# A change to a kernel

A Trainium2 kernel in Tile. Each change is traced through the code before it is run; then its result is given, and at the end why.

## The inputs

The reference program's inputs, by name, type and shape:

~~~text
x: float32 [4, 256, 256]
ctx_512: float32 [4, 64, 64]
g_xattn: float32 [4]
g_ffn: float32 [4]
L0_xattn_Wq: float32 [2048, 256]
L0_xattn_w_kc_q: float32 [16, 128, 192]
L0_xattn_w_kc_kv: float32 [16, 128, 64]
L0_xattn_W_qr: float32 [16, 192, 64]
L0_xattn_W_kr: float32 [16, 64, 64]
L0_xattn_Wo: float32 [256, 2048]
L0_ffn_gate_w: float32 [16, 256]
L0_ffn_gate_b: float32 [16]
L0_ffn_w1: float32 [16, 176, 256]
L0_ffn_b1: float32 [16, 176]
L0_ffn_w2: float32 [16, 256, 176]
L0_ffn_b2: float32 [16, 256]
L0_ffn_w3: float32 [16, 176, 256]
L0_ffn_b3: float32 [16, 176]
L0_ffn_ws1: float32 [352, 256]
L0_ffn_bs1: float32 [352]
L0_ffn_ws2: float32 [256, 352]
L0_ffn_bs2: float32 [256]
L0_ffn_ws3: float32 [352, 256]
L0_ffn_bs3: float32 [352]
L1_xattn_Wq: float32 [2048, 256]
L1_xattn_w_kc_q: float32 [16, 128, 192]
L1_xattn_w_kc_kv: float32 [16, 128, 64]
L1_xattn_W_qr: float32 [16, 192, 64]
L1_xattn_W_kr: float32 [16, 64, 64]
L1_xattn_Wo: float32 [256, 2048]
L1_ffn_w1: float32 [1024, 256]
L1_ffn_b1: float32 [1024]
L1_ffn_w2: float32 [256, 1024]
L1_ffn_b2: float32 [256]
L2_xattn_Wq: float32 [256, 256]
L2_xattn_Wkv_expand: float32 [512, 64]
L2_xattn_Wout: float32 [256, 256]
L2_ffn_weight: float32 [256, 256]
L2_ffn_bias: float32 [256]
L3_xattn_Wq: float32 [256, 256]
L3_xattn_Wkv_expand: float32 [512, 64]
L3_xattn_Wout: float32 [256, 256]
L3_ffn_gate_w: float32 [256, 8]
L3_ffn_w_gate_up: float32 [8, 256, 1024]
L3_ffn_w_down: float32 [8, 512, 256]
L3_ffn_shared_gate_up: float32 [256, 1024]
L3_ffn_shared_down: float32 [512, 256]
~~~

## The kernel

This version passes the check below. Parts that the changes do not touch are left out, as marked.

~~~python
from contextlib import ExitStack
import numpy as np
import concourse.bass as bass
import concourse.tile as tile
from concourse import mybir
from concourse.masks import make_identity
from concourse._compat import with_exitstack
F32 = mybir.dt.float32
BF16 = mybir.dt.bfloat16
F16 = mybir.dt.float16
I32 = mybir.dt.int32
U32 = mybir.dt.uint32
AF = mybir.ActivationFunctionType
ALU = mybir.AluOpType
AX = mybir.AxisListType
P = 128
B, S, D = 4, 256, 256
T = B * S
NT = T // P
TH = 512
NG = T // TH
TPG = TH // P
L, DC = 64, 64
NH, DK, CQ, CQH, R = 16, 128, 192, 96, 64
NP = NH // 2
NQ = NH // 4
EPS = 1e-5
NEG = -1e30
LOWEST = -3e38
TAKEN = 3e38
ROUND = 12582912.0
# ... lines 32 to 36 left out
def _blocks(experts, keep):
    return (T * keep + experts * (P - 1)) // P
# ... lines 39 to 42 left out
BIG = E3 * W3
X0W = E0 * W0
HALF = 16384
EARLY3 = 4
HIDDEN = EARLY3 * W3
C_SLOTS = 3
FIXED = 2 * DC + 8 + 2 * E0 + E0 + 8 + 2 * E3 + 4 + NB0 + 8 + 2 * NT + 1 + L + 2 + 1
FIXED16 = P + NB0 + P + E0 * E0
@with_exitstack
def tile_flamingo(ctx: ExitStack, tc: tile.TileContext, a: dict, out: bass.AP):
    nc = tc.nc
    const = ctx.enter_context(tc.tile_pool(name="const", bufs=1))
    sb = ctx.enter_context(tc.tile_pool(name="sb", bufs=2))
    dram = ctx.enter_context(tc.tile_pool(name="dram", bufs=1, space=bass.MemoryType.DRAM))
    psum = ctx.enter_context(tc.tile_pool(name="psum", bufs=2, space=bass.MemoryType.PSUM))
    def ps_mm():
        return psum.tile([P, 512], F32, tag="mm", name="mm", bufs=4)
    def ps_wide():
        return psum.tile([P, 2, 512], F32, tag="wide", name="wide", bufs=2)
    def t4(shape, name, dtype=F32):
        return sb.tile(shape, dtype, tag="t4", name=name, bufs=6)
    def region(tag, cols, name):
        return sb.tile([P, cols], F32, tag=tag, name=name, bufs=1)
    class Carver:
        def __init__(self, *regions):
            self.left = list(regions)
# ... lines 69 to 81 left out
    def small(shape, name, bufs=3):
        return sb.tile(shape, F32, tag=name, name=name, bufs=bufs)
    kept: dict = {}
    copies = [0]
    def evacuate(dst, src):
        copies[0] += 1
        if copies[0] % 2:
            nc.scalar.copy(dst, src)
        else:
            nc.vector.tensor_copy(dst, src)
    stream = const.tile([P, NT, D], F32, tag="x", name="x")
    x = [stream[:, t, :] for t in range(NT)]
    big = const.tile([P, BIG], F32, tag="big", name="big")
    def load_x(t, engine):
        engine.dma_start(out=x[t], in_=a["x"][t * P : (t + 1) * P, :])
    for t in range(TPG):
        load_x(t, nc.scalar if t % 2 else nc.sync)
    ident = const.tile([P, P], F32, tag="ident", name="ident")
    make_identity(nc, ident)
    ones = const.tile([P, P], F32, tag="ones", name="ones")
    nc.gpsimd.memset(ones, 1.0)
    eps = const.tile([P, 1], F32, tag="eps", name="eps")
    nc.gpsimd.memset(eps, EPS)
    def output_bias(name, src):
        c = const.tile([P, D], F32, tag="b2", name=name)
        nc.gpsimd.dma_start(out=c[: src.shape[0]], in_=src)
        return c
    fixed = const.tile([P, FIXED], F32, tag="fixed", name="fixed")
    fixed16 = const.tile([P, FIXED16], F16, tag="fixed16", name="fixed16")
    left, left16 = [fixed], [fixed16]
    def take(n, pieces=left):
        cut, pieces[0] = pieces[0][:, :n], pieces[0][:, n:]
        return cut
# ... lines 115 to 130 left out
    before = take(P, left16)
    upto = take(E0 * E0, left16).rearrange("p (e f) -> p e f", e=E0)
    ones16 = const.tile([P, P], F16, tag="ones16", name="ones16")
    causal16 = const.tile([P, L], BF16, tag="causal16", name="causal16")
    ident16 = const.tile([P, P], BF16, tag="ident16", name="ident16")
    bias_0 = const.tile([96, 2 * F0], BF16, tag="bias_0", name="bias_0")
    shared_is = const.tile([96, 2], BF16, tag="shared_is", name="shared_is")
    bd_k = const.tile([P, B, P], F32, tag="bd_k", name="bd_k")
    ctxT = const.tile([DC, B, 2, L], F32, tag="ctxT", name="ctxT")
    tg = const.tile([P, 8], F32, tag="tg", name="tg")
    def whole(src, parts=P):
        def load(w):
            nc.sync.dma_start(out=w[:parts, : src.shape[1]], in_=src)
        return load
    def halves(src, n):
        def load(w):
            nc.sync.dma_start(
                out=w[:, : n * src.shape[1]].rearrange("p (c f) -> p c f", c=n),
                in_=src.rearrange("(c p) f -> p c f", p=P),
            )
        return load
    def head_attention(layer, quant):
        def load(w):
            nc.sync.dma_start(out=w[:, :1024], in_=a[f"L{layer}_q_out"])
            nc.sync.dma_start(out=w[:DC, 1024:1536], in_=a[f"L{layer}_kv"])
            if quant:
                nc.sync.dma_start(
                    out=w[:, 1536:2048].rearrange("p (c d) -> p c d", c=2),
                    in_=a["L2_weight"].rearrange("(c p) d -> p c d", p=P),
                )
        return load
# ... lines 162 to 171 left out
    at = [0, 0]
    def issue(upto=C_SLOTS):
        while at[0] < len(loads) and at[0] - at[1] < upto:
            name, load = loads[at[0]]
            w = sb.tile([P, 2048], F32, tag="C", name=f"w_{name}", bufs=C_SLOTS)
            load(w)
            loaded[name] = w
            at[0] += 1
    def used(name):
        del loaded[name]
        at[1] += 1
        issue()
    def load_experts0(lo, hi):
        w = big[:, lo * W0 : hi * W0].rearrange("p (e n) -> p e n", n=W0)
        for name, parts, at, n in (("w13", P, 0, W0U), ("w2", FC0, W0U, 2 * D)):
            nc.sync.dma_start(
                out=w[:parts, :, at : at + n],
                in_=a[f"L0_{name}"][:, lo * n : hi * n].rearrange("p (e n) -> p e n", n=n),
            )
    def load_experts3(lo, hi, after=None):
        for e in range(lo, hi):
            w = big[:, e * W3 : (e + 1) * W3]
            for name, at, n in (("w_gate_up", 0, 2), ("w_down", 4 * F3, 4)):
# ... lines 195 to 199 left out
                if after is not None:
                    tc.add_manual_dep(
# ... lines 202 to 222 left out
    context = sb.tile([P, 512], F32, tag="low", name="context", bufs=1)
    ctx2, kvr = (context[:, i * B * DC : (i + 1) * B * DC].rearrange("p (b d) -> p b d", b=B) for i in range(2))
    nc.sync.dma_start(out=ctx2.rearrange("p b d -> p (b d)"), in_=a["ctx"])
    b2_0 = const.tile([P, D], F32, tag="b2", name="b2_0")[:X0]
    nc.sync.dma_start(out=b2_0, in_=a["L0_b2"])
    def prepare():
# ... lines 229 to 244 left out
        ps = ps_mm()
# ... lines 246 to 249 left out
        ps = ps_mm()
# ... lines 251 to 254 left out
        bias_t = sb.tile([P, 512], F32, tag="low", name="bias_t", bufs=1)[:96, : 2 * F0]
# ... lines 256 to 275 left out
    sums0 = [dram.tile([T + P, D], F32, tag=f"sums0{i}", name=f"sums0{i}") for i in range(2)]
    sums3 = [dram.tile([T + P, D], F32, tag="sums3", name="sums3")]
    def zeroed(rows, zeros):
        nc.sync.dma_start(out=rows.rearrange("(p r) d -> p (r d)", p=P), in_=zeros[:, : rows.shape[0] * D // P])
    def tiled(rows, layer):
        order = "(p t) d -> p t d" if layer == 0 else "(t p) d -> p t d"
        return rows[:T].rearrange(order, t=NT)
    def keep_rows(sums, layer):
        for t in range(NT):
            nc.sync.dma_start(out=tiled(sums, layer)[:, t, :], in_=x[t])
    def layernorm(g, scalar=False):
        mv = small([P, TPG, 2], "mv")
        for i in range(TPG):
            st = small([P, 6], "st")
            nc.vector.bn_stats(st, x[g * TPG + i])
            nc.vector.bn_aggr(mv[:, i, :], st)
        rstd = small([P, TPG], "rstd")
        nc.scalar.activation(rstd, mv[:, :, 1], AF.Sqrt, bias=eps)
        nc.vector.reciprocal(rstd, rstd)
        xn = []
        if scalar:
            shift = small([P, TPG], "shift")
            nc.vector.scalar_tensor_tensor(shift, mv[:, :, 0], -1.0, rstd, ALU.mult, ALU.mult)
        for i in range(TPG):
            n = sb.tile([P, D], F32, tag="xn", name="xn", bufs=6)
            if scalar:
                nc.scalar.activation(n, x[g * TPG + i], AF.Identity, bias=shift[:, i : i + 1], scale=rstd[:, i : i + 1])
                xn.append(n)
                continue
            kept["normal"] = nc.vector.tensor_scalar(
                n, x[g * TPG + i], mv[:, i, 0:1], rstd[:, i : i + 1], ALU.subtract, ALU.mult
            )
            xn.append(n)
        return xn
    def transposed(tiles, dtype=F32):
        xT = sb.tile([P, 2, TH], dtype, tag="xT", name="xT", bufs=2)
        for c in range(2):
            ps = ps_mm()
            for i, n in enumerate(tiles):
                nc.tensor.transpose(ps[:, i * P : (i + 1) * P], n[:, c * P : (c + 1) * P], ident)
            evacuate(xT[:, c, :], ps)
        return xT
    def normalised():
        out = []
        for g in range(NG):
            xn = layernorm(g)
            out.append((transposed(xn), xn))
        return out
    def mm2(ps, w, xT):
        for c in range(2):
            nc.tensor.matmul(ps, w(c), xT[:, c, :], start=(c == 0), stop=(c == 1))
    def exponentials(e, src):
        groups, n = e.shape[1], e.shape[2]
        mx = sb.tile([P, 16], F32, tag="mx", name="mx", bufs=3)[:, :groups]
        nc.vector.tensor_reduce(mx, src, AX.X, ALU.max)
        nc.vector.tensor_tensor(e, src, mx.unsqueeze(2).to_broadcast([P, groups, n]), ALU.subtract)
        nc.scalar.activation(e, e, AF.Exp)
    def weights(e):
        groups, n = e.shape[1], e.shape[2]
        sm = sb.tile([P, 16], F32, tag="sm", name="sm", bufs=3)[:, :groups]
        nc.vector.tensor_reduce(sm, e, AX.X, ALU.add)
        nc.vector.reciprocal(sm, sm)
        nc.gpsimd.tensor_tensor(e, e, sm.unsqueeze(2).to_broadcast([P, groups, n]), ALU.mult)
    def softmax_inplace(e, src):
        exponentials(e, src)
        weights(e)
    def transposed_pairs(e):
        aT = t4([P, NP, P], "attnT")
        ev = e.rearrange("p h l -> p (h l)")
        for half in range(2):
            ps = ps_mm()
            for i in range(4):
                pr = half * 4 + i
                nc.tensor.transpose(ps[:, i * P : (i + 1) * P], ev[:, pr * P : (pr + 1) * P], ident)
            nc.scalar.copy(aT[:, half * 4 : half * 4 + 4, :].rearrange("p i t -> p (i t)"), ps)
        return aT
    def gated_add(t, ps, gate):
        nc.vector.scalar_tensor_tensor(x[t], ps, gate, x[t], ALU.mult, ALU.add)
    def in_flight(scores, attend, gate, beside=iter(())):
        made, outs = {}, {}
        for i in range(NT + 3):
            next(beside, None)
            if i < NT:
                made[i] = scores(i)
            if i >= 3:
                gated_add(i - 3, outs.pop(i - 3)[:, :D], gate)
            if 1 <= i <= NT:
                weights(made[i - 1])
            if 2 <= i < NT + 2:
                outs[i - 2] = attend(i - 2, made.pop(i - 2))
    def in_turn(n, first, second):
        pending = None
        for i in range(n):
            made = first(i)
            if pending is not None:
                second(i - 1, pending)
            pending = made
        second(n - 1, pending)
# ... lines 374 to 376 left out
        rest = wqk[:, 1024:1536].rearrange("p (f s d) -> p f s d", f=NQ, s=2)
        rT = w_rk0[:, : NP * CQ].rearrange("r (h q) -> r h q", h=NP)
        kT = w_rk0[:, NP * CQ :].rearrange("r (h d) -> r h d", h=NP)
        for f2 in range(NQ // 2):
# ... lines 381 to 448 left out
    def fold_output(w_kv, parts):
        wvo = sb.tile([P, NP, D], F32, tag="wvo", name="wvo", bufs=1)
# ... lines 451 to 472 left out
    def at_once(steps):
        while True:
            try:
                next(steps)
            except StopIteration as end:
                return end.value
    def streamed(name, cols, n):
        return [
            lambda i=i: (loaded[f"{name}{i}"][:, :cols], n, lambda: used(f"{name}{i}")) for i in range(2)
        ]
    def latents():
        t = big[:, HALF:].rearrange("p (g r t) -> p g r t", g=NG, r=NP)
        return [t[:, g] for g in range(NG)]
    def latent_attend(qcT, wvo, gate, swapped=False):
        vos: dict = {}
        def values(b):
            v = region(("wqk", "weff")[b % 2], 2048, "vo").rearrange("p (q j o) -> p q j o", q=4, j=2)
            for r in range(2):
# ... lines 491 to 521 left out
        def attend(t, e):
            aT, vo = transposed_pairs(e), vos[t // 2]
            ps = ps_mm()
            for s in range(NP):
                nc.tensor.matmul(ps[:, :D], aT[:, s, :], vo[:, s, :], start=(s == 0), stop=(s == NP - 1))
            return ps
        in_flight(scores, attend, gate)
    def attention0(gate):
# ... lines 530 to 594 left out
        def finished(f, g):
            for up, ps in enumerate(sums.pop((f, g))):
                last.append(nc.scalar.copy(qcT[g][:, 2 * f + up, :], ps))
# ... lines 598 to 622 left out
        tc.add_manual_dep(
# ... lines 624 to 628 left out
        wvo = at_once(output)
        for e in (0, 4, 8):
            load_experts0(e, e + 4)
        latent_attend(qcT, wvo, gate, swapped=True)
# ... lines 633 to 662 left out
        for j, ps in enumerate(pss):
# ... lines 664 to 683 left out
        wvo = yield from fold_output(loaded["L1_kv"][:, : NH * DC], streamed("L1_wo", 2048, NP))
        used("L1_kv")
        return weff, wvo
    def attention1(gate):
        weff, wvo = kept.pop("fold1")
        qcT = latents()
        xT = [transposed(layernorm(0))]
        for g in range(NG):
            for pr in range(NP):
                if g == 0 and pr == NP // 2:
                    xT.append(transposed(layernorm(1)))
                ps = ps_mm()
                mm2(ps, lambda c: weff[:, c, pr * P : (pr + 1) * P], xT[g])
                evacuate(qcT[g][:, pr, :], ps)
        latent_attend(qcT, wvo, gate)
    def keys_values(layer, kbd, vbd):
        kept[layer] = kbd, vbd = (
            kbd.rearrange("p (h b i l) -> p h b i l", h=2, b=B, i=4),
            vbd.rearrange("p (b r j d) -> p b r j d", b=B, r=NP, j=2),
        )
        w_kv = loaded[f"L{layer}"][:DC, 1024:1536]
        nc.gpsimd.memset(vbd, 0.0)
        yield
        for half in range(2):
            ps = ps_mm()
            kT = ps[:, : B * L].rearrange("p (b l) -> p b l", b=B)
            nc.tensor.matmul(kT, w_kv[:, half * P : (half + 1) * P], ctxT[:, :, 0, :], start=True, stop=True)
            if layer == 3:
                for i in range(4):
                    nc.scalar.mul(kbd[:, half, :, i, :], kT, which[:, i : i + 1])
                yield
                continue
            for b in range(B):
                nc.vector.tensor_tensor(
                    kbd[:, half, b],
                    kT[:, b : b + 1, :].to_broadcast([P, 4, L]),
                    which.unsqueeze(2).to_broadcast([P, 4, L]),
                    ALU.mult,
                )
        for b in range(B):
            ps = ps_mm()
            nc.tensor.matmul(
                ps[:, :D], ctxT[:, b].rearrange("d j l -> d (j l)"), w_kv[:, D : 2 * D], start=True, stop=True
            )
            psv = ps[:, :D].rearrange("p (r j d) -> p r j d", r=NP, j=2)
            for j in range(2):
                rows = slice(j * L, (j + 1) * L)
                if layer == 3:
                    nc.scalar.copy(vbd[rows, b, :, j, :], psv[rows, :, j, :])
                else:
                    evacuate(vbd[rows, b, :, j, :], psv[rows, :, j, :])
            yield
    def attention23(layer, gate, beside):
        kbd, vbd = kept.pop(layer)
        w = loaded[f"L{layer}"]
        w_q = w[:, :512].rearrange("p (c o) -> p c o", c=2)
        w_o = w[:, 512:1024].rearrange("p (c o) -> p c o", c=2)
        products, qT = [], []
        for g in range(NG):
            xT = transposed(layernorm(g, layer == 3))
            pss = [ps_mm() for _ in range(2)]
            for half, ps in enumerate(pss):
                mm2(ps, lambda c: w_q[:, c, half * P : (half + 1) * P], xT)
            products.append(pss)
        for pss in products:
            q = sb.tile([P, 2, TH], F32, tag="xT", name="qT", bufs=2)
            for half, ps in enumerate(pss):
                nc.scalar.mul(q[:, half, :], ps, 0.25)
            qT.append(q)
        def scores(t):
            g, i = divmod(t, TPG)
            ps = ps_wide()
            masked = t % 2 == 0
            if masked:
                for a in range(2):
                    nc.tensor.matmul(
                        ps[:, a, :].rearrange("p (h l) -> p h l", l=L),
                        ident16,
                        causal16.unsqueeze(1).to_broadcast([P, 8, L]),
                        start=True,
                        stop=False,
                    )
            for half in range(2):
# ... lines 767 to 776 left out
            src = ps.rearrange("p a (h l) -> p (a h) l", l=L)
            mx = small([P, NH], "mx")
            nc.vector.tensor_reduce(mx, src, AX.X, ALU.max)
            for a in range(2):
                nc.vector.tensor_tensor(
# ... lines 782 to 784 left out
                    .rearrange("p (f i) -> p f i", f=2)
                    .unsqueeze(3)
                    .to_broadcast([P, 2, 4, L]),
                    ALU.subtract,
                )
            nc.scalar.activation(e, e, AF.Exp)
            return e
        def attend(t, e):
# ... lines 793 to 800 left out
                    start=True,
                    stop=True,
                    tile_position=(0, r * 32),
                )
            cT = sb.tile([P, 2 * P], F32, tag="xn", name="ctxTok", bufs=6)
            nc.scalar.copy(cT, ps[:, : 2 * P])
            ps = ps_mm()
            for half in range(2):
                nc.tensor.matmul(
                    ps[:, :D], cT[:, half * P : (half + 1) * P], w_o[:, half, :], start=(half == 0), stop=(half == 1)
                )
            return ps
        in_flight(scores, attend, gate, beside)
        if layer == 3:
            used("L3")
    def keyed(layer, gate):
        beside = iter(())
        if layer == 2:
            values = region("wqk", 2048, "values")
            for _ in keys_values(2, region("weff", 2048, "kbd2"), values[:, :1024]):
                pass
            beside = keys_values(3, region("wvo", 2048, "kbd3"), values[:, 1024:])
        attention23(layer, gate, beside)
        for _ in beside:
            pass
    def chosen(xT, w, n, keep, bias, gate, extra, cut):
        lg = ps_mm()
        for t in range(NT):
            g, i = divmod(t, TPG)
            for c in range(2):
                nc.tensor.matmul(
                    lg[:, t * n : (t + 1) * n], xT[g][:, c, i * P : (i + 1) * P], w[:, c, :], start=(c == 0), stop=(c == 1)
                )
        probs = cut([P, NT, n])
        softmax_inplace(probs, lg[:, : NT * n].rearrange("p (t e) -> p t e", e=n))
        yield
        m = n + 8 - keep
        ranked = cut([P, NT, m])
        nc.vector.memset(ranked[:, :, n:], LOWEST)
        if bias is None:
            nc.vector.tensor_copy(ranked[:, :, :n], probs)
        else:
            nc.vector.tensor_tensor(
                ranked[:, :, :n], probs, bias.unsqueeze(1).to_broadcast([P, NT, n]), ALU.add
            )
        top = cut([P, NT, 8])
        for t in range(NT):
            nc.vector.max(top[:, t, :], ranked[:, t, :n])
        nc.vector.memset(top[:, :, keep:], LOWEST)
        taken = cut([P, NT, m])
        for t in range(NT):
            nc.vector.match_replace(
                out=taken[:, t, :], in_to_replace=top[:, t, :], in_values=ranked[:, t, :], imm_value=TAKEN
            )
        yield
        mask = cut([P, NT, n])
        nc.vector.tensor_tensor(mask, taken[:, :, :n], ranked[:, :, :n], ALU.not_equal)
        cw = sb.tile([P, NT, X0], F32, tag="cw", name="cw", bufs=1)[:, :, : n + extra]
        if extra:
            nc.gpsimd.memset(cw[:, :, n:], 1.0)
        nc.vector.tensor_tensor(cw[:, :, :n], mask, probs, ALU.mult)
        if bias is None:
            total = small([P, NT], "total", 1)
            nc.vector.tensor_reduce(total, top[:, :, :keep], AX.X, ALU.add)
            nc.vector.reciprocal(total, total)
            nc.vector.tensor_tensor(
                cw[:, :, :n], cw[:, :, :n], total.unsqueeze(2).to_broadcast([P, NT, n]), ALU.mult
            )
        gated = cut([P, NT, n])
        nc.vector.tensor_scalar(gated, cw[:, :, :n], gate, None, ALU.mult)
        yield
        return cw, gated, mask
    def placed(mask, n, keep, nb, stride, number, cut, keeping):
        order = [cut([P, NT, 8 + n]) for _ in range(2)]
        for o in order:
            nc.gpsimd.memset(o[:, :, :8], 0.0)
        nc.vector.tensor_copy(order[0][:, :, 8:], mask)
        m16 = cut([P, NT + 1, n], F16)
        nc.vector.memset(m16[:, NT, :], 0.0)
        nc.vector.tensor_copy(m16[:, :NT, :], mask)
        ps = ps_mm()
        pos_ps = ps[:, : (NT + 1) * n].rearrange("p (t e) -> p t e", e=n)
        nc.tensor.matmul(pos_ps, before, m16, start=True, stop=False)
        for j in range(1, NT + 1):
            nc.tensor.matmul(pos_ps[:, j:, :], ones16, m16[:, : NT + 1 - j, :], start=False, stop=(j == NT))
        step, at = 1, 0
        while step < n:
            a_, b_ = order[at], order[1 - at]
            nc.vector.tensor_tensor(b_[:, :, 8:], a_[:, :, 8:], a_[:, :, 8 - step : 8 - step + n], ALU.add)
            step, at = 2 * step, 1 - at
        rank = cut([P, NT, n])
        nc.vector.tensor_tensor(rank, order[at][:, :, 8:], mask, ALU.mult)
        yield
        pos = cut([P, NT + 1, n])
        nc.vector.tensor_copy(pos, pos_ps)
# ... lines 896 to 900 left out
        nc.vector.tensor_tensor(
            per[:, :, :8],
            pos[:, NT, :].unsqueeze(2).to_broadcast([P, n, 8]),
            full.unsqueeze(1).to_broadcast([P, n, 8]),
            ALU.is_gt,
        )
        nc.vector.tensor_reduce(nblocks, per[:, :, :8], AX.X, ALU.add)
        nc.vector.tensor_tensor(
            per, nblocks.unsqueeze(1).to_broadcast([P, n, n]), upto[:, :n, :n], ALU.mult
        )
        nc.vector.tensor_reduce(ends, per, AX.X, ALU.add)
        nc.vector.tensor_tensor(first, ends, nblocks, ALU.subtract)
        place_of = cut([P, NT, n])
        nc.vector.scalar_tensor_tensor(
            place_of, first.unsqueeze(1).to_broadcast([P, NT, n]), float(P), pos[:, :NT, :], ALU.mult, ALU.add
        )
        yield
        dest = cut([P, keep * NT])
        rank2, place2 = (v.rearrange("p t e -> p (t e)") for v in (rank, place_of))
        for k in range(keep):
            nc.vector.scalar_tensor_tensor(own[:, k, :], rank2, float(k + 1), place2, ALU.is_equal, ALU.mult)
        nc.vector.tensor_reduce(dest, own.rearrange("p k (t e) -> p (k t) e", e=n), AX.X, ALU.add)
        blk = cut([P, keep * NT])
        off = cut([P, keep * NT])
        nc.vector.tensor_scalar(blk, dest, (1.0 - P) / 2, 1.0 / P, ALU.add, ALU.mult)
        nc.vector.tensor_scalar(blk, blk, ROUND, None, ALU.add)
        nc.vector.tensor_scalar(blk, blk, ROUND, None, ALU.subtract)
# ... lines 928 to 931 left out
        ps = ps_mm()
# ... lines 933 to 958 left out
        offset = keeping([1, nb], I32)
# ... lines 960 to 971 left out
    def stored(normal, layer, n):
        xd = dram.tile([T, D + n], F32, tag=f"xd{layer}", name=f"xd{layer}")
        for g, xn in enumerate(normal):
            for i, n in enumerate(xn):
                t = g * TPG + i
                nc.sync.dma_start(out=tiled(xd, layer)[:, t, :D], in_=n)
        return xd
    def with_weights(xd, layer, gated):
        nc.sync.dma_start(out=tiled(xd, layer)[:, :, D:], in_=gated)
    class Experts:
        def __init__(self, route, xd, n, nb, stride, width, chunk, sums, w, bias, hTs, between):
            self.gather, self.scatter, self.expert, self.offset, self.used = route
            self.xd, self.experts, self.nb, self.stride = xd, n, nb, stride
            self.width, self.chunk, self.n = width, chunk, width // chunk
            self.sums, self.w, self.bias, self.hTs = sums, w, bias, hTs
            self.between = between
            self.ring = [sb.tile([P, 4, D], F32, tag="xT", name="ring", bufs=2) for _ in range(2)]
            self.weight: dict = {}
            self.xs: dict = {}
            self.at: dict = {}
            self.st: dict = {}
        def fetch(self, b):
            xs = sb.tile([P, D + self.experts], F32, tag="xn", name="xs", bufs=6)
            nc.gpsimd.indirect_dma_start(
                out=xs,
                out_offset=None,
                in_=self.xd,
                in_offset=bass.IndirectOffsetOnAxis(ap=self.gather[:, b : b + 1].bitcast(U32), axis=0),
            )
            self.xs[b] = xs
# ... lines 1002 to 1023 left out
        def up(self, b):
            st, r, n = self.st[b], self.at[b], self.width
            ps = ps_wide()
            s = st[:, D : D + n]
            if self.bias is not None:
                nc.tensor.matmul(
                    ps[:, 0, : 2 * n], self.bias[1][:, b : b + 1].to_broadcast([96, P]), self.bias[0], start=True, stop=False
                )
                for c in range(2):
                    nc.tensor.matmul(
                        ps[:, 0, : 2 * n],
                        st[:, c * P : (c + 1) * P],
                        self.w[:, bass.ds(r + c * 2 * n, 2 * n)],
                        start=False,
                        stop=(c == 1),
                    )
                gate, lin = ps[:, 0, :n], ps[:, 0, n : 2 * n]
            else:
                for c in range(2):
                    for k in range(2):
                        nc.tensor.matmul(
                            ps[:, k, :n],
                            st[:, c * P : (c + 1) * P],
                            self.w[:, bass.ds(r + (2 * c + k) * n, n)],
                            start=(c == 0),
                            stop=(c == 1),
                        )
                gate, lin = ps[:, 0, :n], ps[:, 1, :n]
            nc.scalar.activation(s, gate, AF.Silu)
            nc.vector.scalar_tensor_tensor(s, lin, self.weight.pop(b), s, ALU.mult, ALU.mult)
        def turn_hidden(self, b):
            st, f = self.st[b], self.chunk
            ps = ps_mm()
            for j in range(self.n):
                nc.tensor.transpose(ps[:f, j * P : (j + 1) * P], st[:, D + j * f : D + (j + 1) * f], ident)
            hT = self.hTs(st, b)
            nc.scalar.copy(hT, ps[:f, : self.n * P])
            self.st[b] = st, hT
        def down(self, b):
            (st, hT), r = self.st.pop(b), self.at.pop(b) + 4 * self.width
            ps = ps_mm()
            for j in range(self.n):
                nc.tensor.matmul(
                    ps[:, :D],
                    hT[:, j * P : (j + 1) * P],
                    self.w[: self.chunk, bass.ds(r + j * D, D)],
                    start=(j == 0),
                    stop=(j == self.n - 1),
                )
            y = self.ring[b // 4 % 2][:, b % 4, :]
            if b % 2:
                nc.vector.tensor_copy(y, ps[:, :D])
            else:
                nc.scalar.copy(y, ps[:, :D])
            nc.gpsimd.indirect_dma_start(
                out=self.sums[b % len(self.sums)],
                out_offset=bass.IndirectOffsetOnAxis(ap=self.scatter[:, b : b + 1].bitcast(U32), axis=0),
                in_=y,
                in_offset=None,
                compute_op=ALU.add,
            )
        def run(self, sure):
            self.blocks(0, sure, self.between)
            used = nc.values_load(self.used, min_val=0, max_val=self.nb)
            with tc.If(used > sure):
                self.blocks(sure, self.nb, lambda i: None)
# ... lines 1090 to 1104 left out
    def behind(later, sooner):
        tc.add_manual_dep(
            later.ins,
            sooner.ins.name,
            mybir.DependencyInfo(mybir.DependencyClass.NoSync, mybir.DependencyReason.DATA),
            reason="not sooner",
        )
    def in_three(n, first, second, third):
        for i in range(n + 2):
            for k, f in enumerate((first, second, third)):
                if 0 <= i - k < n:
                    f(i - k)
    def ffn0(gate):
# ... lines 1118 to 1123 left out
        def routing():
            cw, gated, mask = yield from chosen(xT, gate0, E0, K0, gate0_b, gate, 2, cut)
            route.append(cw)
            with_weights(xd, 0, gated)
            route.append((yield from placed(mask, E0, K0, NB0, W0, number0, cut, places)))
# ... lines 1129 to 1133 left out
        def up(t):
            g, i = divmod(t, TPG)
            ps = ps_wide()
            for j in range(2):
                nc.tensor.matmul(
                    ps[:, j, : 2 * F0], shared_is[:, j : j + 1].to_broadcast([96, P]), bias_0, start=True, stop=False
                )
            for c in range(2):
                for j in range(2):
                    nc.tensor.matmul(
                        ps[:, j, : 2 * F0], xT[g][:, c, i * P : (i + 1) * P], s13[:, j, c, :], start=False, stop=(c == 1)
                    )
            st = t4([P, 1024], "shared")
            s = st[:, : 2 * F0].rearrange("p (j f) -> p j f", j=2)
            nc.scalar.activation(s, ps[:, :, :F0], AF.Silu)
            nc.vector.tensor_tensor(s, ps[:, :, F0 : 2 * F0], s, ALU.mult)
            held[t] = st
            next(steps, None)
        def turn(t):
            ps = ps_mm()
            for j in range(4):
                nc.tensor.transpose(ps[:FC0, j * P : (j + 1) * P], held[t][:, j * FC0 : (j + 1) * FC0], ident)
            nc.scalar.copy(held[t][:FC0, 512:], ps[:FC0])
            next(steps, None)
        def down(t):
            hT = held.pop(t)[:FC0, 512:]
            ps = ps_mm()
            for j in range(4):
                nc.tensor.matmul(
                    ps[:, :D], hT[:, j * P : (j + 1) * P], s2[:, j // 2, j % 2, :], start=(j == 0), stop=False
                )
            pt = ps_mm()
            nc.tensor.transpose(pt[:X0, :P], route[0][:, t, :], ident)
            cwT = sb.tile([P, D], F32, tag="xn", name="cwT", bufs=6)[:X0, :P]
            nc.scalar.copy(cwT, pt[:X0, :P])
            nc.tensor.matmul(ps[:, :D], cwT, b2_0, start=False, stop=True)
            gated_add(t, ps[:, :D], gate)
        in_three(NT, up, turn, down)
        for _ in steps:
# ... lines 1173 to 1180 left out
        def hTs(st, b):
            return st[:FC0, 432:688]
# ... lines 1183 to 1185 left out
        def between(i):
            if i % 3 == 2 and not ended:
                try:
                    next(fold)
                except StopIteration as end:
                    ended.append(end.value)
            if i > 32 and ended:
                next(ternary, None)
        moe = Experts(placing, xd, E0, NB0, W0, F0, FC0, sums0, big[:, : E0 * W0], (bias_0, choice), hTs, between)
        moe.run(SURE0)
        kept["fold1"] = ended[0]
        for t in range(NT):
            if t % TPG == 0:
                tiles = slice(t, t + TPG)
                nc.sync.dma_start(out=stream[:, tiles, :], in_=tiled(sums0[0], 0)[:, tiles, :])
                more = t4([P, TPG, D], "more")
                nc.scalar.dma_start(out=more, in_=tiled(sums0[1], 0)[:, tiles, :])
            if t % 2 == 0:
                two, its = slice(t, t + 2), slice(t % TPG, t % TPG + 2)
                done = nc.vector.tensor_tensor(stream[:, two, :], stream[:, two, :], more[:, its, :], ALU.add)
        load_experts3(0, EARLY3, done)
        for _ in ternary:
            pass
    def ffn3(gate):
        normal = normalised()
        xT = [xt for xt, _ in normal]
        xd = stored([xn for _, xn in normal], 3, E3)
        cut = Carver(*(region(tag, 2048, "scratch3") for tag in ("weff", "wqk")))
        route: list = []
        def routing():
            _, gated, mask = yield from chosen(xT, gate3, E3, K3, None, gate, 0, cut)
            with_weights(xd, 3, gated)
            route.append((yield from placed(mask, E3, K3, NB3, W3, number3, cut, cut)))
        steps = routing()
        next(steps)
        gu = loaded["L3_sgu"].rearrange("p (c k n) -> p c k n", c=2, k=2)
        dn = loaded["L3_sd"][:, :1024].rearrange("p (f o) -> p f o", f=4)
        held: dict = {}
        def up(t):
            g, i = divmod(t, TPG)
            ps = ps_wide()
            for c in range(2):
                for k in range(2):
                    nc.tensor.matmul(
                        ps[:, k, :], xT[g][:, c, i * P : (i + 1) * P], gu[:, c, k, :], start=(c == 0), stop=(c == 1)
                    )
            st = t4([P, 1024], "shared")
            s = st[:, :F3]
            nc.scalar.activation(s, ps[:, 0, :], AF.Silu)
            nc.vector.tensor_tensor(s, ps[:, 1, :], s, ALU.mult)
            held[t] = st
            next(steps, None)
        def turn(t):
            ps = ps_mm()
            for j in range(4):
                nc.tensor.transpose(ps[:, j * P : (j + 1) * P], held[t][:, j * P : (j + 1) * P], ident)
            nc.scalar.copy(held[t][:, 512:], ps)
            next(steps, None)
        def down(t):
            hT = held.pop(t)[:, 512:]
            ps = ps_mm()
            for j in range(4):
                nc.tensor.matmul(ps[:, :D], hT[:, j * P : (j + 1) * P], dn[:, j, :], start=(j == 0), stop=(j == 3))
            gated_add(t, ps[:, :D], gate)
        in_three(NT, up, turn, down)
        for _ in steps:
            pass
        used("L3_sgu")
        used("L3_sd")
        keep_rows(sums3[0], 3)
        hidden = region("wvo", 2048, "hidden3")
        def hTs(st, b):
            return hidden[:, (b % 4) * 512 : (b % 4 + 1) * 512]
        moe = Experts(route[0], xd, E3, NB3, W3, F3, P, sums3, big, None, hTs, lambda i: None)
        moe.run(SURE3)
    def ternary(k):
        return loaded[f"L1_w{k}"][:, :1024].bitcast(BF16)
    def three_terms(terms, v, rest):
        nc.scalar.copy(terms[0], v)
        nc.gpsimd.tensor_tensor(rest, v, terms[0], ALU.subtract)
        nc.vector.tensor_copy(terms[1], rest)
        nc.vector.tensor_tensor(terms[2], rest, terms[1], ALU.subtract)
    def ternary1():
        n = D * 1024
        sums = small([P, 2], "sums", 1)
        for k in range(2):
            part = small([P, 16], "part", 2)
            for i in range(4):
                nc.vector.tensor_reduce(
                    part[:, i * 4 : (i + 1) * 4],
                    loaded[f"L1_w{k + 1}"][:, i * 512 : (i + 1) * 512].rearrange("p (a b) -> p a b", a=4),
                    AX.X,
                    ALU.add,
                    apply_absolute_value=True,
                )
                yield
            nc.vector.tensor_reduce(sums[:, k : k + 1], part, AX.X, ALU.add)
        ps = ps_mm()
        nc.tensor.matmul(ps[:, :2], ones, sums, start=True, stop=True)
        thr = small([P, 2], "thr", 1)
        nthr = small([P, 2], "nthr", 1)
        nc.vector.tensor_scalar(thr, ps[:, :2], 1.0 / n, 0.7, ALU.mult, ALU.mult)
        nc.vector.tensor_scalar(nthr, thr, -1.0, None, ALU.mult)
        for k in range(2):
            for i in range(4):
                v = loaded[f"L1_w{k + 1}"][:, i * 512 : (i + 1) * 512]
                low = sb.tile([P, 512], F32, tag="low", name="low", bufs=1)
                nc.vector.tensor_scalar(low, v, nthr[:, k : k + 1], None, ALU.is_le)
                nc.vector.scalar_tensor_tensor(
                    ternary(k + 1)[:, i * 512 : (i + 1) * 512], v, thr[:, k : k + 1], low, ALU.is_ge, ALU.subtract
                )
                yield
    def ffn1(gate):
        b2_1 = output_bias("b2_1", a["L1_b2"].partition_broadcast(P))
        w1 = ternary(1).rearrange("p (c f) -> p c f", c=2)
        w2 = ternary(2).rearrange("p (f o) -> p f o", f=8)
        hidden = big[:, HIDDEN:].bitcast(BF16).rearrange("p (g k f t) -> p g k f t", g=NG, k=3, f=8)
        def inputs(g):
            two = sb.tile([P, 2, 2, TH], BF16, tag="xT", name="xT", bufs=2)
            more = t4([P, 1024], "more")
            third = more[:, :512].bitcast(BF16).rearrange("p (c t) -> p c t", c=2)
            xn = layernorm(g)
            for c in range(2):
                ps = ps_mm()
                for i, n in enumerate(xn):
                    nc.tensor.transpose(ps[:, i * P : (i + 1) * P], n[:, c * P : (c + 1) * P], ident)
                rest = more[:, 512:]
                nc.scalar.copy(two[:, 0, c, :], ps)
                nc.vector.tensor_tensor(rest, ps, two[:, 0, c, :], ALU.subtract)
                nc.scalar.copy(two[:, 1, c, :], rest)
                nc.vector.tensor_tensor(third[:, c, :], rest, two[:, 1, c, :], ALU.subtract)
            return two[:, 0], two[:, 1], third
        xT = [inputs(0)]
        def up(g):
            for f2 in range(4):
                if g == 0 and f2 == 2:
                    xT.append(inputs(1))
                h = t4([P, 2, TH], "h")
                for j in range(2):
                    f = 2 * f2 + j
                    ps = ps_mm()
                    for k, term in enumerate(xT[g]):
                        for c in range(2):
                            nc.tensor.matmul(
                                ps,
                                w1[:, c, f * P : (f + 1) * P],
                                term[:, c, :],
                                start=(k == 0 and c == 0),
                                stop=(k == 2 and c == 1),
                            )
                    nc.scalar.activation(h[:, j, :], ps, AF.Gelu, bias=b1_1[:, f : f + 1])
                three_terms([hidden[:, g, k, 2 * f2 : 2 * f2 + 2, :] for k in range(3)], h, h)
            return hidden[:, g]
        def down(g, terms):
            for i in range(TPG):
                ps = ps_mm()
                for f in range(8):
                    for k in range(3):
                        nc.tensor.matmul(
                            ps[:, :D],
                            terms[:, k, f, i * P : (i + 1) * P],
                            w2[:, f, :],
                            start=(f == 0 and k == 0),
                            stop=(f == 7 and k == 2),
                        )
                y = sb.tile([P, D], F32, tag="xn", name="y", bufs=6)
                nc.vector.tensor_tensor(y, ps[:, :D], b2_1, ALU.add)
                gated_add(g * TPG + i, y, gate)
        in_turn(NG, up, down)
        used("L1_w1")
        used("L1_w2")
        load_experts3(EARLY3, E3)
    def weights2(gate):
        w = loaded["L2"][:, 1536:2048].rearrange("p (c d) -> p c d", c=2)
        ws = small([P, 2], "ws", 1)
        inv = small([P, 2], "wsi", 1)
        largest = nc.vector.tensor_reduce(ws, w, AX.X, ALU.max, apply_absolute_value=True)
        behind(largest, kept["normal"])
        nc.vector.tensor_scalar(ws, ws, 1e-8, 1.0 / 127.0, ALU.max, ALU.mult)
        nc.vector.reciprocal(inv, ws)
        wq = t4([P, 2, D], "wq")
        for c in range(2):
            q = wq[:, c, :]
            nc.vector.tensor_scalar(q, w[:, c, :], inv[:, c : c + 1], ROUND, ALU.mult, ALU.add)
            nc.vector.tensor_scalar(q, q, ROUND, 127.0, ALU.subtract, ALU.min)
            nc.vector.tensor_scalar(q, q, -128.0, ws[:, c : c + 1], ALU.max, ALU.mult)
        nc.vector.tensor_scalar(wq, wq, gate, None, ALU.mult)
        wqT = sb.tile([P, 768], F32, tag="hits", name="wqT", bufs=1)[:, :512].rearrange("p (d o) -> p d o", d=2)
        ps = ps_mm()
        for d in range(2):
            for c in range(2):
                nc.tensor.transpose(
                    ps[:, d * D + c * P : d * D + (c + 1) * P], wq[:, c, d * P : (d + 1) * P], ident
                )
        nc.scalar.copy(wqT.rearrange("p d o -> p (d o)"), ps)
        return wqT
    def ffn2(gate):
        bias_2 = output_bias("bias_2", a["L2_bias"].partition_broadcast(P))
        used("L2")
        wqT = kept.pop("weights2")
        nc.gpsimd.tensor_tensor(bias_2, bias_2, gate.to_broadcast([P, D]), ALU.mult)
        for g in range(NG):
            xn = layernorm(g, True)
            tiles = stream[:, g * TPG : (g + 1) * TPG, :]
            nc.gpsimd.tensor_tensor(tiles, tiles, bias_2.unsqueeze(1).to_broadcast([P, TPG, D]), ALU.add)
            xs = small([P, TPG], "xs")
            xi = small([P, TPG], "xi")
            for i, n in enumerate(xn):
                nc.vector.tensor_reduce(xs[:, i : i + 1], n, AX.X, ALU.max, apply_absolute_value=True)
            nc.vector.tensor_scalar(xs, xs, 1.0 / 127.0, 1e-12, ALU.mult, ALU.max)
            nc.vector.reciprocal(xi, xs)
            for i, n in enumerate(xn):
                nc.vector.tensor_scalar(n, n, xi[:, i : i + 1], 127.0, ALU.mult, ALU.min)
                nc.vector.tensor_scalar(n, n, ROUND, ROUND, ALU.add, ALU.subtract)
            xqT = transposed(xn)
            for i in range(TPG):
                ps = ps_mm()
                for d in range(2):
                    nc.tensor.matmul(
                        ps[:, :D], xqT[:, d, i * P : (i + 1) * P], wqT[:, d, :], start=(d == 0), stop=(d == 1)
                    )
                gated_add(g * TPG + i, ps[:, :D], xs[:, i : i + 1])
    steps = [
        attention0,
        ffn0,
        attention1,
        ffn1,
        lambda gate: keyed(2, gate),
        ffn2,
        lambda gate: keyed(3, gate),
        ffn3,
    ]
    for i, step in enumerate(steps):
        k = 4 * (i % 2) + i // 2
        if step is ffn1:
            kept["weights2"] = weights2(tg[:, 6:7])
        step(tg[:, k : k + 1])
    for i in range(4):
        rows = slice(i * T // 4, (i + 1) * T // 4)
        to, of = (v[rows].rearrange("(p r) d -> p (r d)", r=4) for v in (out, sums3[0]))
        engine = nc.scalar if i % 2 else nc.sync
        engine.dma_start(out=to, in_=of)
def _rope(length, dim):
    f32 = np.float32
    inv = f32(1.0) / np.power(f32(10000.0), np.arange(0, dim, 2, dtype=f32) / f32(dim))
    f = np.arange(length, dtype=f32)[:, None] * inv[None, :].astype(f32)
    return np.repeat(np.sin(f), 2, axis=-1), np.repeat(np.cos(f), 2, axis=-1)
def _halves(w):
    return w.reshape(2, P, -1).transpose(1, 0, 2).reshape(P, -1)
def _layout(i):
    a = {
        "x": i["x"].reshape(T, D),
        "ctx": np.tile(i["ctx_512"].transpose(1, 0, 2).reshape(L, -1), (2, 1)),
# ... lines 1439 to 1442 left out
    a["ropeq"] = np.stack([np.tile(ropeq[:64], (2, 1, 1, 1)), np.tile(ropeq[64:], (4, 1, 1, 1))], axis=1)
# ... lines 1444 to 1446 left out
    ropek = np.tile(np.stack([cos, sin], axis=1), (2, 1, 1))
    for n in (0, 1):
# ... lines 1449 to 1460 left out
        if n == 0:
# ... lines 1462 to 1464 left out
            a["L0_qk"] = np.concatenate([wq, kc], axis=2)
        else:
            a["L1_qr"] = w["W_qr"].reshape(NH, 2, CQH, R).transpose(2, 1, 0, 3).reshape(CQH, -1)
            kr = w["W_kr"].reshape(NP, 2, DC, R).transpose(1, 3, 0, 2).reshape(2 * R, -1)
# ... lines 1469 to 1483 left out
    a["L0_b13"] = np.tile(np.pad(np.concatenate([b1, b3], axis=1), ((0, 32 - X0), (0, 0))), (3, 1))
# ... lines 1485 to 1493 left out
    a["L2_weight"] = i["L2_ffn_weight"]
    a["L2_bias"] = i["L2_ffn_bias"]
    for k in ("w_gate_up", "w_down", "shared_gate_up", "shared_down"):
        a[f"L3_{k}"] = i[f"L3_ffn_{k}"]
    a["fixed"], a["fixed16"] = _fixed(i, ropek)
    return {k: np.ascontiguousarray(v) for k, v in a.items()}
def _fixed(i, ropek):
# ... lines 1501 to 1524 left out
    def beside(parts, dtype):
        parts = [p.reshape(P, -1) if p.ndim > 1 else np.tile(p, (P, 1)) for p in parts]
        return np.concatenate(parts, axis=1).astype(dtype)
    return beside(wide, np.float32), beside(narrow, np.float16)
def kernel(**inputs):
# ... lines 1530 to 1534 left out
    aps = {
        k[3:]: nc.dram_tensor(k, v.shape, mybir.dt.from_np(v.dtype), kind="ExternalInput").ap()
        for k, v in arrays.items()
    }
    out = nc.dram_tensor("out_dram", (T, D), F32, kind="ExternalOutput").ap()
# ... lines 1540 to 1544 left out
~~~

## The check

Each version is built for the chip and then run in the instruction-level simulator with its race detector on. The run must end, and the outputs must be finite and agree with the reference within bounds. A version can fail by a data race, a semaphore race, a deadlock, NaN or inf, wrong values, a read of memory that it has not written, or a refusal by the build. The simulator fills memory that was never written with NaN and refuses most reads of bytes that still belong to an earlier tile. Tile gives a tile its slot at its first write; tiles of one tag take their slots in the order in which the code first writes them, while other ready work may be reordered; a deadlock over slots is found when the kernel is built.

## Change 1, to the kernel above

~~~diff
--- before.py
+++ after.py
@@ -813,13 +813,19 @@
         in_flight(scores, attend, gate, beside)
         if layer == 3:
             used("L3")
+    def beside2(keys):
+        for i in range(NT + 3):
+            if i == NT + 1:
+                kept["rounded"] = rounded(0)
+            next(keys, None)
+            yield
     def keyed(layer, gate):
         beside = iter(())
         if layer == 2:
             values = region("wqk", 2048, "values")
             for _ in keys_values(2, region("weff", 2048, "kbd2"), values[:, :1024]):
                 pass
-            beside = keys_values(3, region("wvo", 2048, "kbd3"), values[:, 1024:])
+            beside = beside2(keys_values(3, region("wvo", 2048, "kbd3"), values[:, 1024:]))
         attention23(layer, gate, beside)
         for _ in beside:
             pass
@@ -1260,10 +1266,10 @@
         moe.run(SURE3)
     def ternary(k):
         return loaded[f"L1_w{k}"][:, :1024].bitcast(BF16)
-    def three_terms(terms, v, rest):
+    def three_terms(terms, v, rest, scalar):
         nc.scalar.copy(terms[0], v)
-        nc.gpsimd.tensor_tensor(rest, v, terms[0], ALU.subtract)
-        nc.vector.tensor_copy(terms[1], rest)
+        nc.vector.tensor_tensor(rest, v, terms[0], ALU.subtract)
+        (nc.scalar.copy if scalar else nc.vector.tensor_copy)(terms[1], rest)
         nc.vector.tensor_tensor(terms[2], rest, terms[1], ALU.subtract)
     def ternary1():
         n = D * 1024
@@ -1318,7 +1324,7 @@
         xT = [inputs(0)]
         def up(g):
             for f2 in range(4):
-                if g == 0 and f2 == 2:
+                if g == 0 and f2 == 1:
                     xT.append(inputs(1))
                 h = t4([P, 2, TH], "h")
                 for j in range(2):
@@ -1334,7 +1340,7 @@
                                 stop=(k == 2 and c == 1),
                             )
                     nc.scalar.activation(h[:, j, :], ps, AF.Gelu, bias=b1_1[:, f : f + 1])
-                three_terms([hidden[:, g, k, 2 * f2 : 2 * f2 + 2, :] for k in range(3)], h, h)
+                three_terms([hidden[:, g, k, 2 * f2 : 2 * f2 + 2, :] for k in range(3)], h, h, f2 % 2 == 1)
             return hidden[:, g]
         def down(g, terms):
             for i in range(TPG):
@@ -1370,7 +1376,8 @@
             nc.vector.tensor_scalar(q, q, ROUND, 127.0, ALU.subtract, ALU.min)
             nc.vector.tensor_scalar(q, q, -128.0, ws[:, c : c + 1], ALU.max, ALU.mult)
         nc.vector.tensor_scalar(wq, wq, gate, None, ALU.mult)
-        wqT = sb.tile([P, 768], F32, tag="hits", name="wqT", bufs=1)[:, :512].rearrange("p (d o) -> p d o", d=2)
+        kept_2 = sb.tile([P, 768], F32, tag="hits", name="kept_2", bufs=1)
+        wqT = kept_2[:, :512].rearrange("p (d o) -> p d o", d=2)
         ps = ps_mm()
         for d in range(2):
             for c in range(2):
@@ -1378,33 +1385,36 @@
                     ps[:, d * D + c * P : d * D + (c + 1) * P], wq[:, c, d * P : (d + 1) * P], ident
                 )
         nc.scalar.copy(wqT.rearrange("p d o -> p (d o)"), ps)
-        return wqT
+        bias_2 = kept_2[:1, 512:]
+        nc.sync.dma_start(out=bias_2, in_=a["L2_bias"].partition_broadcast(1))
+        nc.vector.tensor_scalar(bias_2, bias_2, gate[:1], None, ALU.mult)
+        return wqT, bias_2
+    def rounded(g):
+        xn = layernorm(g, True)
+        xs = small([P, TPG], "xs")
+        xi = small([P, TPG], "xi")
+        for i, n in enumerate(xn):
+            nc.vector.tensor_reduce(xs[:, i : i + 1], n, AX.X, ALU.max, apply_absolute_value=True)
+        nc.vector.tensor_scalar(xs, xs, 1.0 / 127.0, 1e-12, ALU.mult, ALU.max)
+        nc.vector.reciprocal(xi, xs)
+        for i, n in enumerate(xn):
+            nc.vector.tensor_scalar(n, n, xi[:, i : i + 1], ROUND, ALU.mult, ALU.add)
+            nc.vector.tensor_scalar(n, n, ROUND, xs[:, i : i + 1], ALU.subtract, ALU.mult)
+        return xn
     def ffn2(gate):
-        bias_2 = output_bias("bias_2", a["L2_bias"].partition_broadcast(P))
         used("L2")
-        wqT = kept.pop("weights2")
-        nc.gpsimd.tensor_tensor(bias_2, bias_2, gate.to_broadcast([P, D]), ALU.mult)
+        wqT, bias_2 = kept.pop("weights2")
         for g in range(NG):
-            xn = layernorm(g, True)
-            tiles = stream[:, g * TPG : (g + 1) * TPG, :]
-            nc.gpsimd.tensor_tensor(tiles, tiles, bias_2.unsqueeze(1).to_broadcast([P, TPG, D]), ALU.add)
-            xs = small([P, TPG], "xs")
-            xi = small([P, TPG], "xi")
-            for i, n in enumerate(xn):
-                nc.vector.tensor_reduce(xs[:, i : i + 1], n, AX.X, ALU.max, apply_absolute_value=True)
-            nc.vector.tensor_scalar(xs, xs, 1.0 / 127.0, 1e-12, ALU.mult, ALU.max)
-            nc.vector.reciprocal(xi, xs)
-            for i, n in enumerate(xn):
-                nc.vector.tensor_scalar(n, n, xi[:, i : i + 1], 127.0, ALU.mult, ALU.min)
-                nc.vector.tensor_scalar(n, n, ROUND, ROUND, ALU.add, ALU.subtract)
-            xqT = transposed(xn)
+            xqT = transposed(kept.pop("rounded") if g == 0 else rounded(g))
             for i in range(TPG):
+                t = g * TPG + i
                 ps = ps_mm()
+                nc.tensor.matmul(ps[:, :D], ones[:1], bias_2, start=True, stop=False)
                 for d in range(2):
                     nc.tensor.matmul(
-                        ps[:, :D], xqT[:, d, i * P : (i + 1) * P], wqT[:, d, :], start=(d == 0), stop=(d == 1)
+                        ps[:, :D], xqT[:, d, i * P : (i + 1) * P], wqT[:, d, :], start=False, stop=(d == 1)
                     )
-                gated_add(g * TPG + i, ps[:, :D], xs[:, i : i + 1])
+                nc.vector.tensor_tensor(x[t], ps[:, :D], x[t], ALU.add)
     steps = [
         attention0,
         ffn0,
~~~

### Trace

**1. The hunks, in order.**
- `beside2`: a new generator around `keys_values(3, ...)`. At its tenth trip it calls `rounded(0)`; this touches `x[0..3]`, tag `xn` (6 slots), and smalls `mv`, `st`, `rstd`, `shift`, `xs`, `xi`.
- `keyed`: wraps the layer 3 generator for layer 2.
- `three_terms`: first subtract moves from GpSimd to Vector; the `terms[1]` copy alternates Scalar/Vector.
- `ffn1.up`: `inputs(1)` is traced at f2 == 1; tags `xT`, `t4`, `xn`, `mm`.
- `weights2`: the `hits` tile [P, 768] is named whole; columns 512..767 of partition 0 hold the bias, loaded by a sync DMA and scaled by the gate.
- `rounded`: takes over the quantiser; `xs` is folded into `n`.
- `ffn2`: bias enters PSUM through a K = 1 matmul; the final op is a plain add; tag `b2` loses one tile.

**2. Trips of `beside2`.** `in_flight` runs `for i in range(NT + 3)`, 11 trips, each starting with `next(beside, None)`. Trip k of `in_flight` resumes `beside2` at its own i = k. For layer 3 `keys_values` yields once after the memset, twice in the half loop and four times in the b loop: 7 yields. Trips 0 to 6 take them, trip 7 ends the generator, and later trips return None. So `kept[3]` is set in trip 0 and all bytes of `kbd`/`vbd` are traced by trip 7. The eleventh yield is at i = 10, and the closing `for _ in beside` finishes the loop without new work. Can StopIteration escape inside the generator? No, because of the default in `next(keys, None)`.

**3. Does `rounded(0)` see finished rows?** It is called at i = 9 = NT + 1. Gated adds are traced for `i - 3`: by the end of trip 8, rows 0 to 5 are done. `layernorm(0, True)` reads `x[g * TPG + i]`, rows 0 to 3. `gated_add(6)` and `gated_add(7)` come in trips 9 and 10 and write other rows. In the first trips nothing of `x` is read by it. The read-after-write on rows 0..3 is in traced order, so Tile places the waits. Rows 4..7 are normalised by `rounded(1)` inside `ffn2`, after all adds. Values are therefore right.

**4. Could held `xn` tiles starve the tag?** Order of first writes: cT2, cT3, cT4, cT5, cT6, n0, n1, n2, n3, cT7 (`attend(7)` is in trip 9). With 6 slots, n0 can reuse cT0's slot, n3 cT3's, cT7 cT4's; all are read by already traced transposed-side matmuls of `attend(0..4)`. Live until `ffn2`: four. Then `transposed(kept.pop("rounded") ...)` reads n0..n3, and `rounded(1)` needs four slots: two from cT5/cT6 style releases, the others after those transposes, which precede it. No cycle. `xqT` needs an `xT` slot; the two `qT` tiles are last read by `scores`, done at trip 7.

**5. Smalls.** `xs`, `xi`, `mv`, `rstd`, `shift` have 3 slots each; two groups fit outright. `xs` now dies at the last `tensor_scalar` of its group. The `xs` of `Experts.fetch` uses tag `xn`, so no clash. Python names: `rounded` is bound in the enclosing function before `steps` run.

**6. The rounding arithmetic.** Before: multiply, min 127, add and subtract ROUND. Now `n * xi + ROUND`, then `(n - ROUND) * xs`. Does dropping min matter? |n * xi| is at most 127 plus a few ulp, which rounds to 127. The multiply result is fp32 before the add, as the Trainium skill's Vector page gives fp32 internal compute; the stored tile is F32, so integers survive. Scaling by `xs` before the matmul instead of after differs only by rounding near 1e-7. A pointer scalar beside an immediate already appears in `q, q, -128.0, ws[:, c : c + 1]`.

**7. The bias path.** `kept_2[:1, 512:]` is [1, 256], and the broadcast of 1 over D = 256 matches. Writer: the sync DMA, then `tensor_scalar` in place with `gate[:1]`, which is [1, 1]. The gate passed is `tg[:, 6:7]`; for `ffn2`, i = 5 gives k = 4 * 1 + 2 = 6, the same column. `wq` is multiplied by this gate too. So ps = gate * bias + gate * (xq xs) W, and x + ps equals the old sum. The old layernorm also preceded the bias add, hence the statistics agree.

**8. Lifetime of `hits`.** The tile has one slot; the first traced write is `nc.scalar.copy(wqT...)`, then the DMA to other columns. `wqT` already had to live from here to `ffn2`. No next taker by name is printed (`placed` is partly left out), and the last read of `kept_2`, in the `ffn2` matmuls, precedes `ffn3` in code order. Partitions 1..127 of columns 512.. stay unwritten; are they read? Only `bias_2`, one partition, is read.

**9. The K = 1 matmul.** `ones[:1]` is [1, 128] stationary, F32, memset at the start; `bias_2` is [1, 256] moving, F32, same partition 0. Output `ps[:, :D]` is 128 x 256 fp32, half a bank. `start=True, stop=False` opens, then d = 0 has start=False and d = 1 stop=True. The PSUM page of the Trainium skill says a matmul without `first_mm` adds where the bit is set: the first sets all four quadrants, columns 0..255, which are exactly those the others write. Each `ps_mm` tile is its own bank, so no other group clears the bits. Vector then reads ps plus `x[t]`, one PSUM input: legal.

**10. `three_terms`.** `rest` is `v` is `h`. Scalar copies h to bf16 `terms[0]`; Vector writes h - terms[0] over h; then f2 = 0, 2 use Vector, f2 = 1, 3 Scalar for `terms[1]`; Vector forms `terms[2]`. Is in-place subtraction hazardous here? Shapes [P, 2, 512] align element for element, and the destination equals the first input exactly. Cross-engine and same-engine reads follow traced order, with Tile's waits. Both SBUF inputs start at partition 0. The one printed caller passes four arguments; callers in omitted lines cannot be seen.

**11. `inputs(1)` at f2 == 1.** `xT` has 2 slots: `two` of g = 0 and of g = 1. `t4` order: wq, more0, h0, more1, h1, h2: six, and h3 reuses wq's slot, last read by the `weights2` transposes. In `up(1)`, h's reuse h0, h1 and so on, while more0 is finished after `up(0)`. `xn` of g = 0 was transposed before. `xT[1]` exists before `up(1)` reads it. No tile is waited on by its own producer.

**12. Removed work.** The old bias tile in `b2` went with its GpSimd multiply and stream add; the remaining `b2_1` is unaffected. `used("L2")` stays after `attention23`, and `rounded` reads nothing of `L2`. No footprint grows: `hits` stays 768 columns.

**13. Weighing.** No step reached a fault. The riskiest new access is `rounded(0)` inside `in_flight`, reading the residual stream while adds are in progress; it is closed by `if i == NT + 1`, after rows 0..5 are added. Second is the one-row bias, written in `weights2` before its only reader. A residual risk is expert selection in `ffn3` shifting from fp32 reordering, which the printed lines make small. Forecast: the version should pass.

Verdict before the run: it passes the check (chance of passing: 88 in 100).

### Result

The version passed the check. It also gave the right result on a Trainium2 chip.

## Why change 1 passed

A near version deadlocked:

~~~text
DeadlockException: Deadlock detected!
Tile b2_1_5041 (needed by I-5042, InstDMACopy from kernel.py::107) is waiting for a slot of tag 'b2' of pool 'const' (bufs=1); all of that tag's slots are held by bias_2_5038.
Tile w_L3_sgu_5526 (needed by I-5527, InstDMACopy from kernel.py::147) is waiting for a slot of tag 'C' of pool 'sb' (bufs=3); all of that tag's slots are held by w_L1_w2_3250, w_L2_3366, w_L3_5523.
Tile mm_5411 (needed by I-5412, InstMatmult from kernel.py::1350) is waiting for a slot of tag 'mm' (without tag= or offset=, a tile's tag is its name) of pool 'psum' (bufs=4); all of that tag's slots are held by mm_5299, mm_5327, mm_5355, mm_5383.
[cut]
~~~

From that version to this one:

~~~diff
--- before.py
+++ after.py
@@ -1377,5 +1377,6 @@
             nc.vector.tensor_scalar(q, q, -128.0, ws[:, c : c + 1], ALU.max, ALU.mult)
         nc.vector.tensor_scalar(wq, wq, gate, None, ALU.mult)
-        wqT = sb.tile([P, 768], F32, tag="hits", name="wqT", bufs=1)[:, :512].rearrange("p (d o) -> p d o", d=2)
+        kept_2 = sb.tile([P, 768], F32, tag="hits", name="kept_2", bufs=1)
+        wqT = kept_2[:, :512].rearrange("p (d o) -> p d o", d=2)
         ps = ps_mm()
         for d in range(2):
@@ -1385,6 +1386,7 @@
                 )
         nc.scalar.copy(wqT.rearrange("p d o -> p (d o)"), ps)
-        bias_2 = output_bias("bias_2", a["L2_bias"].partition_broadcast(P))
-        nc.vector.tensor_scalar(bias_2, bias_2, gate, None, ALU.mult)
+        bias_2 = kept_2[:1, 512:]
+        nc.sync.dma_start(out=bias_2, in_=a["L2_bias"].partition_broadcast(1))
+        nc.vector.tensor_scalar(bias_2, bias_2, gate[:1], None, ALU.mult)
         return wqT, bias_2
     def rounded(g):
@@ -1408,5 +1410,5 @@
                 t = g * TPG + i
                 ps = ps_mm()
-                nc.tensor.matmul(ps[:, :D], ones[:1], bias_2[:1], start=True, stop=False)
+                nc.tensor.matmul(ps[:, :D], ones[:1], bias_2, start=True, stop=False)
                 for d in range(2):
                     nc.tensor.matmul(
~~~

`weights2` is traced before `step(...)` enters `ffn1`, while its results are last read in `ffn2`. The tiles it returns therefore stay live across all of `ffn1`.

The near version put the bias there with `output_bias`, which uses tag `b2` of `const` with bufs=1. `ffn1` then needs that slot for `b2_1`. `bias_2` is released only after the bias matmuls of `ffn2`, whose `mm` tiles take their slots after those of `ffn1`, and the held `mm` tiles of `ffn1` wait for `nc.vector.tensor_tensor(y, ps[:, :D], b2_1, ALU.add)`. That is a cycle. The message names it: `b2_1_5041` waits, and `bias_2_5038` holds the slot. The wait on tag `C` is likely a consequence: `w_L1_w2_3250` is read by the matmuls of `ffn1` that wait for `mm` tiles.

This version writes `bias_2 = kept_2[:1, 512:]`. The `hits` tile has 768 columns and `wqT` uses 512, leaving exactly D = 256, in a tile that already had to live until `ffn2`. No new slot is held. The earlier passing kernel was protected because it called `output_bias` for `bias_2` inside `ffn2`, after the last read of `b2_1`.

The rule comes from the message and the code: a one-slot tag cannot hold a tile across the whole life of another tile of that tag.

The trace in hindsight. The forecast was right. Steps 8 and 12 carry it: the bias shares the `hits` tile, and `b2_1` "is unaffected". Neither spells out that holding a `b2` tile from `weights2` to `ffn2` would deadlock, and step 13 ranks `rounded(0)` riskiest instead.

Step 4 is false in "n0 can reuse cT0's slot, n3 cT3's, cT7 cT4's". Seven tiles, cT0 to cT6, precede n0 in six slots, so with the oldest reused first these are cT1, cT4 and cT5. Its "two from cT5/cT6 style releases" is false too: with n0 to n3 held, the other two slots then hold cT6 and cT7. The conclusion survives.

Step 8 leaves any next `hits` user to unprinted lines. The pass settles the doubts over slots and expert selection for this check.

To carry over. When a tile's allocation moves ahead of a step and its last read stays after that step, check whether the step first writes another tile of the same one-slot tag. Spare columns of a tile that already lives that long add no held slot.
